# A change to a kernel

A Trainium2 kernel in raw Bass. Each change is traced through the code before it is run; then its result is given, and at the end why.

## The inputs

The reference program's inputs, by name, type and shape:

~~~text
x: float32 [3125, 256]
src: int32 [53125]
dst: int32 [53125]
edge_weight: float32 [53125]
L1_gnn_W_heads: float32 [8, 64, 256]
L1_gnn_b_heads: float32 [8, 64]
L1_gnn_a_heads: float32 [8, 128]
L1_gnn_g_heads: float32 [8, 64]
L1_gnn_beta_heads: float32 [8, 64]
L1_gnn_W_out: float32 [256, 512]
L1_gnn_b_out: float32 [256]
L1_gnn_a_out: float32 [512]
L1_gnn_g_out: float32 [256]
L1_gnn_beta_out: float32 [256]
~~~

## The kernel

This version passes the check below. Parts that the changes do not touch are left out, as marked.

~~~python
import concourse.bass as bass
from concourse import mybir
from contextlib import ExitStack
F32 = mybir.dt.float32
I32 = mybir.dt.int32
BF16 = mybir.dt.bfloat16
FP16 = mybir.dt.float16
U16 = mybir.dt.uint16
ALU = mybir.AluOpType
ACT = mybir.ActivationFunctionType
AX = mybir.AxisListType
P = 128
N = 3125
C = 256
HALF = C // 2
E = 53125
HEADS, D = 8, 64
HD = HEADS * D
T = -(-N // P)
LAST = N - (T - 1) * P
COLS = 420
FULL = E // COLS
TAIL = E - FULL * COLS
GP = 2
GROUPS = (E + T * (GP * P - 1)) // (GP * P)
CHUNKS = GROUPS * GP
QUAD = 4
QUADS = CHUNKS // QUAD
UNROLL = 4
SLOTS = UNROLL * QUAD
TILE_AT = 4
ROUNDS = CHUNKS // SLOTS
W1 = HD + HEADS
W2 = C + 1
BATCH = 10
BATCHES = COLS // BATCH
CODE = 1 << 13
ACT_COLS = (3, 4, 4, 4)
CUT = (0, 14 * SLOTS, CHUNKS)
WIDEST = max(CUT[1], CHUNKS - CUT[1])
SPREAD = 52
RING = 2
FIELDS = 5 * P
SLOT_W = BATCH * (FIELDS + WIDEST) // 2
BLOCK = 5
HEAD_BLOCKS = [range(t, min(T, t + 4)) for t in range(0, T, 4)]
EPS = 1e-5
ALPHA = 0.2
GROUP = GP * P
def tiles_done(groups):
    return sum(1 for t in range(T) if (E + (t + 1) * (GROUP - 1)) // GROUP <= groups)
FIRST = next(q for q in range(QUADS) if tiles_done(2 * q + 2))
BLOCKS = [range(tiles_done(2 * q), tiles_done(2 * q + 2)) for q in range(FIRST, QUADS)]
SUMS0 = 6
HEAD_EARLY = 2
HEAD_AT = [next(q for q in range(QUADS) if tiles_done(2 * q + 2) >= HEAD_BLOCKS[n].stop) + 1 for n in range(HEAD_EARLY)]
assert HEAD_AT[-1] + 6 < QUADS
EARLY = BLOCKS[-3].stop
assert tiles_done(GROUPS) == T and all(1 <= len(b) <= 2 for b in BLOCKS) and len(BLOCKS) < 16
assert CHUNKS % SLOTS == 0 and CHUNKS <= 512 and P * COLS >= E and FULL < P and COLS % BATCH == 0
assert SLOT_W <= 12 * HD and T % BLOCK == 0 and all(c % 2 == 0 for c in CUT)
def build(nc, x, src, dst, edge_weight, W_heads, b_heads, a_heads, g_heads, beta_heads,
          W_out, b_out, a_out, g_out, beta_out, out):
    ctx = ExitStack()
    with ctx:
        def sb(name, shape, dt=F32):
            return ctx.enter_context(nc.sbuf_tensor(name, shape, dt))
        def sem(name):
            return ctx.enter_context(nc.semaphore(name))
        ctx.enter_context(nc.allow_non_contiguous_dma(reason="small weight vectors"))
        bank = [ctx.enter_context(nc.psum_tensor(f"bank{i}", [P, 512], F32)) for i in range(8)]
        turned = [bank[i][:, 0:QUAD * P // 2].bitcast(BF16) for i in range(2)]
        table_a = nc.dram_tensor("table_a", (T * P, HALF), F32, kind="Internal").ap()
        table_b = nc.dram_tensor("table_b", (T * P, HALF), F32, kind="Internal").ap()
        table_1 = nc.dram_tensor("table_1", (T * P, W1), F32, kind="Internal").ap()
        table_2 = nc.dram_tensor("table_2", (T * P, W2), F32, kind="Internal").ap()
        iota_f = sb("iota_f", [P, 512])
        pairs_made = sb("pairs_made", [P, (P + CHUNKS) // 2])
        iota_sum, pairs_kept = bank[3][:, 0:P], bank[3][:, P:P + (P + CHUNKS) // 2]
        iota_lane, iota_chunk = pairs_kept[:, 0:P // 2].bitcast(BF16), pairs_kept[:, P // 2:].bitcast(FP16)
        row_i = sb("row_i", [P, 1], I32)
        row_f = sb("row_f", [P, 1])
        ident = sb("ident", [P, P])
        ident_bf = sb("ident_bf", [P, P], BF16)
        before = sb("before", [P, P], BF16)
        pick = sb("pick", [P, T, T], BF16)
        unsplit = sb("unsplit", [64, T], BF16)
        base_split = sb("base_split", [64, COLS], BF16)
        ones = sb("ones", [P, COLS])
        eps = sb("eps", [P, 1])
        scratch = sb("scratch", [P, 12 * HD])
        def carve(at, a, b):
            return scratch[:, at:at + a * b].rearrange("p (a b) -> p a b", a=a)
        in_tile = scratch[:, 0:T * COLS // 2].bitcast(BF16).rearrange("p (t c) -> p t c", t=T)
        msg = carve(0, 2 * QUAD, HD)
        square = carve(0, 8, HD)
        neg_exp = [bank[4 + i][:, 0:C] for i in range(4)]
        offset_row = bank[0][:, 0:C]
        final = carve(6 * HD, 4, C)
        prep = scratch[:, T * COLS // 2:T * COLS // 2 + 2 * COLS].bitcast(I32)
        ohT = scratch[:, 8 * HD:9 * HD].bitcast(BF16).rearrange("p (a b) -> p a b", a=2)
        featT = carve(10 * HD, 2, HD)
        off_by = carve(10 * HD, 2 * QUAD, P)
        scratch2 = sb("scratch2", [P, 7 * COLS])
        def row_of(n, width=COLS):
            return scratch2[:, n * COLS:n * COLS + width]
        lo_i, tile_no, pos, pos_i = row_of(0).bitcast(I32), row_of(1).bitcast(BF16)[:, 0:COLS], row_of(2), row_of(3).bitcast(I32)
        summed, base = row_of(4)[0:T, :], row_of(3)[0:T, :]
        base_i, base_part = row_of(0).bitcast(I32)[0:T, :], row_of(4).bitcast(I32)[0:T, :]
        mask_now = row_of(5, 2 * COLS).bitcast(BF16).rearrange("p (a c) -> p a c", a=4)
        s_odd, s_node = row_of(4, WIDEST), row_of(5, WIDEST)
        iota_i = row_of(2, 512).bitcast(I32)
        stage_1 = row_of(0, 4 * W1).rearrange("p (a c) -> p a c", a=4)
        stage_2 = row_of(0, 4 * W2).rearrange("p (a c) -> p a c", a=4)
        square_early = [scratch2[:, 0:2 * HD], scratch2[:, 2 * W1 + 2 * T * HEADS:2 * W1 + 2 * T * HEADS + 2 * HD]]
        at = 2 * W1
        head_mean = scratch2[:, at:at + T * HEADS].rearrange("p (t h) -> p t h", h=HEADS)
        head_var = scratch2[:, at + T * HEADS:at + 2 * T * HEADS].rearrange("p (t h) -> p t h", h=HEADS)
        xs = sb("xs", [P, T, C])
        work = sb("work", [P, T, HD])
        stats = sb("stats", [P, T, 6])
        mv = sb("mv", [P, T, 2])
        rstd = sb("rstd", [P, T])
        nbias = sb("nbias", [P, T])
        norm = work[:, :, 0:C]
        acc = {"S": work[:, :, C:C + HALF + 1], "D": work[:, :, 0:HALF + 1]}
        s_src1 = sb("s_src1", [P, T, HEADS])
        s_src2 = sb("s_src2", [P, T, 1])
        s_rest = [scratch[:, 9 * HD + i * T * HEADS:9 * HD + (i + 1) * T * HEADS].rearrange("p (t h) -> p t h", h=HEADS) for i in range(2)]
        given = sb("given", [P, 15, COLS])
        nat = {"src": given[:, 0, :].bitcast(I32), "dst": given[:, 1, :].bitcast(I32)}
        nat_w = given[:, 2, :]
        node_f = {"S": given[:, 2, :], "D": given[:, 1, :]}
        def pairs(row, dt):
            return given[:, row, :].bitcast(dt).rearrange("p (c two) -> p c two", two=2)
        row_bits, w_low, w_mid = prep[:, 0:COLS], prep[:, COLS:2 * COLS], given[:, 14, :].bitcast(I32)
        w_coded = [pairs(3, BF16), pairs(4, FP16)]
        row_coded = given[:, 5, :].bitcast(U16)[:, 0:COLS]
        lane = {"S": pairs(6, BF16), "D": pairs(10, BF16)}
        chunk = {"S": pairs(7, FP16), "D": pairs(11, FP16)}
        node_coded = {"S": pairs(8, FP16), "D": pairs(12, FP16)}
        row_mid_f = {"S": given[:, 9, :], "D": given[:, 13, :]}
# ... lines 143 to 154 left out
        def ring_field(slot, f, dt=BF16):
            a = (scratch if slot == 0 else sort_ring)[:, f * BATCH * P // 2:(f + 1) * BATCH * P // 2]
            return a.bitcast(dt).rearrange("p (j c) -> p j c", c=P)
# ... lines 158 to 170 left out
        def sum0(g):
            return bank[4 + g // 2 % 3][:, g % 2 * (HALF + 1):(g % 2 + 1) * (HALF + 1)]
        def scores1(t):
            return bank[7 if t % 2 else 1][:, 0:2 * HEADS]
        def row_slots(a, n):
            return (rows_near if a < SLOTS // 2 else rows_far)[:, a % (SLOTS // 2):a % (SLOTS // 2) + n, :]
# ... lines 177 to 182 left out
        def square_of(t):
            if t < HEAD_BLOCKS[HEAD_EARLY].start:
                return square_early[t % 4 // 2][:, t % 2 * HD:(t % 2 + 1) * HD]
            return square[:, t % 8, :]
        def square_frees(t):
            return t - 3 if t < HEAD_BLOCKS[HEAD_EARLY].start else t - 7
        def two_tiles(n, step):
            a = HEAD_BLOCKS[n].start + 2 * step
            return range(a, a + 2)
        def z_block(n, k):
            return z_rings[n % 3][:, k * HD:(k + 1) * HD]
        def exp_block(n, k):
            at = (n % 2 * 4 + k) * HD
            return given[:, :, :].rearrange("p a c -> p (a c)")[:, at:at + HD]
# ... lines 197 to 205 left out
        ah = sb("ah", [P, 4 * 2 * HEADS])
        ahT = sb("ahT", [P, 2, 2 * HEADS])
        bh_col = sb("bh_col", [P, 4])
        bah = sb("bah", [P, 2 * HEADS])
        woT = sb("woT", [P, 4, C + 2])
        ao = sb("ao", [P, 4])
        bo_col = sb("bo_col", [P, 2])
        bao = sb("bao", [P, 2])
        q_pad = sem("q_pad")
        pad_row = sem("pad_row")
        q_x = sem("q_x")
        q_edges = {k: sem(f"q_edges_{k}") for k in ("src", "dst", "w")}
        pool_chain = sem("pool_chain")
        bits_made = sem("bits_made")
        fields_made = sem("fields_made")
        masked = sem("masked")
        rows_scaled = sem("rows_scaled")
        q_weights = sem("q_weights")
        q_gains = sem("q_gains")
        iota_made = sem("iota_made")
        consts_made = sem("consts_made")
        dve_chain = sem("dve_chain")
        act_chain = sem("act_chain")
        pe_chain = sem("pe_chain")
        w_evac = sem("w_evac")
        counted = sem("counted")
        tiles_found = sem("tiles_found")
        tiles_in_row = sem("tiles_in_row")
        offsets = sem("offsets")
        acc_zeroed = sem("acc_zeroed")
        ranked = sem("ranked")
        columns_added = sem("columns_added")
        base_made = sem("base_made")
        placed_in = sem("placed_in")
        lane_ready = sem("lane_ready")
        fields_ready = sem("fields_ready")
        col_ready = sem("col_ready")
        col_free = sem("col_free")
        edges_sorted = sem("edges_sorted")
        stats_ready = sem("stats_ready")
        moments_ready = sem("moments_ready")
        std_ready = sem("std_ready")
        nb_ready = sem("nb_ready")
        normed = sem("normed")
        tab_ab = sem("tab_ab")
        tab_1 = [sem(f"tab_1{i}") for i in range(4)]
        tab_2 = [sem(f"tab_2{i}") for i in range(4)]
        gathered = [sem(f"gathered{i}") for i in range(SLOTS)]
        chunks_summed = sem("chunks_summed")
        oh_ready = {o: sem(f"oh_ready_{o}") for o in "SD12"}
        sum_ready = {o: sem(f"sum_ready_{o}") for o in "12"}
        sum_free = {o: sem(f"sum_free_{o}") for o in "SD12"}
        ohT_psum = {o: sem(f"ohT_psum_{o}") for o in "12"}
        ohT_ready = {o: sem(f"ohT_ready_{o}") for o in "12"}
        ssrc_ready = {o: sem(f"ssrc_ready_{o}") for o in "12"}
        off_made = {o: sem(f"off_made_{o}") for o in "12"}
        z_ready = {o: sem(f"z_ready_{o}") for o in "12"}
        lrelu_ready = {o: sem(f"lrelu_ready_{o}") for o in "12"}
        e_ready = {o: sem(f"e_ready_{o}") for o in "12"}
        msg_ready = {o: sem(f"msg_ready_{o}") for o in "12"}
        featT_psum = {o: sem(f"featT_psum_{o}") for o in "12"}
        featT_ready = {o: sem(f"featT_ready_{o}") for o in "12"}
        dense_psum = {o: sem(f"dense_psum_{o}") for o in "12"}
        dense_dve = {o: sem(f"dense_dve_{o}") for o in "12"}
        acc_cleared = sem("acc_cleared")
        s_split = sem("s_split")
        cols_made = sem("cols_made")
        head_sum = sem("head_sum")
        head_vars = sem("head_vars")
        head_std = sem("head_std")
        head_scales = sem("head_scales")
        head_normed = sem("head_normed")
        relu_made = sem("relu_made")
        exp_made = sem("exp_made")
        z_made = sem("z_made")
        centred = sem("centred")
        squared = sem("squared")
        square_used = sem("square_used")
        gained = sem("gained")
        offset_in_psum = sem("offset_in_psum")
        offset_added = sem("offset_added")
        exp_ready = sem("exp_ready")
        z_done = sem("z_done")
        final_ready = sem("final_ready")
        q_out = [sem(f"q_out{i}") for i in range(4)]
        rank_banks = (bank[6:8], bank[4:7])
        def batch_after(step):
            return (step + 1) * BATCHES // SPREAD - 1 if step < SPREAD and (step + 1) * BATCHES // SPREAD > step * BATCHES // SPREAD else None
        def part_beside(phase, step):
            if phase == 0 and step >= CUT[1] // QUAD:
                return 2, "D", 0, batch_after(step - CUT[1] // QUAD)
            return (1, "S", 1, batch_after(step)) if phase == 0 else (3, "D", 1, batch_after(step))
        def tile_numbers(engine, o, at, n):
            return nc.values_load_multi_w_load_instructions(
                group_tile[o][0:1, bass.ds(at, n)], engines=[engine], min_val=0, max_val=T - 1,
                skip_runtime_bounds_check_because="clamped to T - 1 when made")[1]
        block = ctx.enter_context(nc.Block())
        @block.sync
        def _(sp):
            sp.wait_ge(q_pad, 3)
            for k, d, a in (("src", src, nat["src"]), ("dst", dst, nat["dst"]), ("w", edge_weight, nat_w)):
                sp.dma_start(a[0:FULL, :], d[0:FULL * COLS].rearrange("(p c) -> p c", c=COLS)).then_inc(q_edges[k], 16)
                sp.dma_start(a[FULL:FULL + 1, 0:TAIL], d[FULL * COLS:E][None, :]).then_inc(q_edges[k], 16)
            sp.wait_ge(pad_row, 1)
            sp.dma_start(xs[:, 0:T - 1, :], x[0:(T - 1) * P, :].rearrange("(t p) c -> p t c", p=P)).then_inc(q_x, 16)
            sp.dma_start(xs[0:LAST, T - 1, :], x[(T - 1) * P:N, :]).then_inc(q_x, 16)
            sp.dma_start(wh[:, :, :], W_heads.rearrange("(k q) d f -> (q d) k f", q=2)).then_inc(q_weights, 16)
            sp.wait_ge(q_pad, 4)
            for q in range(2):
                for s in range(2):
                    sp.dma_start(ah[D * q:D * q + D, q + HEADS * s:q + HEADS * s + 18 * 3 + 1:18],
                                 a_heads.rearrange("(k q) (s d) -> q s d k", q=2, s=2)[q, s]).then_inc(q_weights, 16)
            sp.dma_start(bh_col[:, :], b_heads.rearrange("(k q) d -> (q d) k", q=2)).then_inc(q_weights, 16)
            sp.dma_start(wo[:, :, :], W_out.rearrange("(k p) f -> p k f", p=P)).then_inc(q_weights, 16)
            sp.dma_start(ao[:, :], a_out.rearrange("(a p) -> p a", p=P)).then_inc(q_weights, 16)
            sp.dma_start(bo_col[:, :], b_out.rearrange("(k p) -> p k", p=P)).then_inc(q_weights, 16)
            sp.wait_ge(normed, T)
            for table, half in ((table_a, 0), (table_b, 1)):
                sp.dma_start(table.rearrange("(t p) c -> p t c", p=P),
                             work[:, :, half * HALF:(half + 1) * HALF]).then_inc(tab_ab, 16)
            sp.wait_ge(edges_sorted, 4)
            sp.dma_start(bias["1"], b_heads.rearrange("h d -> (h d)").partition_broadcast(P)).then_inc(q_gains, 16)
            sp.dma_start(bias["2"], b_out.partition_broadcast(P)).then_inc(q_gains, 16)
            sp.dma_start(cols[:, 0:4], g_heads.rearrange("(k q) d -> (q d) k", q=2)).then_inc(q_gains, 16)
            sp.dma_start(cols[:, 4:8], beta_heads.rearrange("(k q) d -> (q d) k", q=2)).then_inc(q_gains, 16)
            sp.dma_start(go[:, :], g_out.partition_broadcast(P)).then_inc(q_gains, 16)
            sp.dma_start(betao[:, :], beta_out.partition_broadcast(P)).then_inc(q_gains, 16)
            for o, table, width, landed in (("1", table_1, W1, tab_1), ("2", table_2, W2, tab_2)):
                for t in range(T):
                    sp.wait_ge(dense_dve[o], t + 1)
                    sp.dma_start(table[t * P:(t + 1) * P, :], (stage_1 if o == "1" else stage_2)[:, t % 4, 0:width]).then_inc(landed[t % 4], 16)
            for t in range(T):
                n = P if t < T - 1 else LAST
                sp.wait_ge(final_ready, t + 1)
                sp.dma_start(out[t * P:t * P + n, :], final[0:n, t % 4, :]).then_inc(q_out[t % 4], 16)
            for k in range(4):
                sp.wait_ge(q_out[k], 16 * ((T + 3 - k) // 4))
        @block.gpsimd
        def _(pool):
            nc.gpsimd.iota(iota_i[:, :], pattern=[[1, 512]], base=0, channel_multiplier=0).then_inc(iota_made, 1)
            nc.gpsimd.iota(row_i[:, :], pattern=[[0, 1]], base=0, channel_multiplier=1).then_inc(iota_made, 1)
            nc.gpsimd.memset(xs[:, T - 1, :], 0.0).then_inc(pad_row, 1)
            def gather(table, to, order, c):
                nc.gpsimd.indirect_dma_start(
                    out=to, out_offset=None, in_=table[:, :],
                    in_offset=bass.IndirectOffsetOnAxis(ap=s_idx[order][:, c:c + 1], axis=0),
                ).then_inc(gathered[c % SLOTS], 16)
            def gather_layer0(phase, order, table):
                for c in range(CHUNKS):
                    if c in CUT:
                        pool.wait_ge(edges_sorted, phase * 2 + CUT.index(c) + 1)
                    pool.wait_ge(chunks_summed, phase * CHUNKS + c + 1)
                    gather(table, rows0[:, c % SLOTS, 0:HALF], order, c)
            def gather_layer1(o, table, width):
                for c in range(CHUNKS):
                    if c >= SLOTS and o == "1":
                        pool.wait_ge(msg_ready[o], c + 1 - SLOTS)
                    elif c >= SLOTS:
                        pool.wait_ge(sum_ready[o], (c - SLOTS) // GP + 1)
                    gather(table, row_slots(c % SLOTS, 1)[:, 0, 0:width], "S", c)
            linked = [0]
            def link(ins):
                linked[0] += 1
                ins.then_inc(pool_chain, 1)
                pool.wait_ge(pool_chain, linked[0])
            g = nc.gpsimd
            def both(a):
                return a.unsqueeze(2).to_broadcast([P, COLS, 2])
            def weight_codes():
                g.tensor_copy(pairs(3, U16), nat_w.bitcast(U16).rearrange("p (c two) -> p c two", two=2)[:, :, 1:2].to_broadcast([P, COLS, 2]))
                pool.wait_ge(bits_made, 1)
                g.tensor_scalar(pairs(4, U16), both(w_low), float(CODE), None, ALU.add)
                link(g.tensor_scalar(w_mid, w_mid, float(CODE + 16), None, ALU.add))
            def index_fields(o, n, other):
                pool.wait_ge(bits_made, n)
                link(g.tensor_scalar(node_coded[o].bitcast(U16), both(other), float(CODE), None, ALU.add))
                g.tensor_copy(node_f[o], node_coded[o][:, :, 0])
                link(g.tensor_tensor(row_bits, row_bits, w_mid, ALU.add))
                link(g.tensor_copy(row_coded, row_bits))
                g.tensor_copy(row_mid_f[o], row_coded.bitcast(FP16)).then_inc(fields_made, 1)
            pool.wait_ge(q_edges["w"], 32)
            weight_codes()
            index_fields("S", 1, nat["dst"])
            pool.wait_ge(lane_ready, 3)
            for t in range(0, T, BLOCK):
                nc.gpsimd.memset(work[:, t:t + BLOCK, C:HD], 0.0).then_inc(acc_zeroed, 1)
            index_fields("D", 2, nat["src"])
            pool.wait_ge(tab_ab, 32)
            nc.gpsimd.memset(acc["D"], 0.0).then_inc(acc_zeroed, 1)
            gather_layer0(0, "S", table_a)
            gather_layer0(1, "D", table_b)
            def clear(o, t, width):
                n = next(n for n, b in enumerate(BLOCKS if o == "1" else HEAD_BLOCKS) if t in b)
                pool.wait_ge(featT_psum[o], n + 1 if o == "1" else 4 * (n + 1))
                nc.gpsimd.memset(work[:, t, 0:width], 0.0).then_inc(acc_cleared, 1)
            for t in range(T):
                clear("1", t, HD)
            for k in range(4):
                pool.wait_ge(tab_1[k], 16 * ((T + 3 - k) // 4))
            gather_layer1("1", table_1, W1)
            for n in range(HEAD_EARLY, len(HEAD_BLOCKS) + 3):
                if 2 <= n < len(HEAD_BLOCKS) + 2:
                    pool.wait_ge(head_scales, n - 1)
# ... lines 409 to 422 left out
            for t in range(T):
                pool.wait_ge(z_done, t + 1)
                if t >= 4:
                    pool.wait_ge(q_out[t % 4], 16 * (t // 4))
                nc.gpsimd.tensor_tensor(final[:, t % 4, :], work[:, t, 0:C], xs[:, t, :], ALU.add).then_inc(final_ready, 1)
        @block.scalar
        def _(act):
            def place_fields(part, o, b):
                n = part * BATCHES + b
                act.wait_ge(lane_ready, n + 1)
                for j in range(BATCH):
                    c = b * BATCH + j
                    last = nc.scalar.activation(oh_row[n % RING][:, j, :], oh_lane[n % RING][:, j, :], ACT.Copy,
                                                scale=row_mid_f[o][:, c:c + 1])
                    if j < ACT_COLS[part]:
                        last = nc.scalar.activation(oh_node[n % RING][:, j, :], oh_lane[n % RING][:, j, :], ACT.Copy,
                                                    scale=node_f[o][:, c:c + 1])
                last.then_inc(fields_ready, 1)
            def scale_rows(o, phase, q):
                for k in range(QUAD):
                    c, slot = q * QUAD + k, (q * QUAD + k) % SLOTS
                    act.wait_ge(gathered[slot], 16 * (phase * ROUNDS + c // SLOTS + 1))
                    nc.scalar.activation(rows0[:, slot, 0:HALF], rows0[:, slot, 0:HALF], ACT.Copy,
                                         scale=s_w[o][:, c:c + 1]).then_inc(rows_scaled, 1)
            def normalise(t):
                nc.scalar.activation(norm[:, bass.ds(t, 1), :].rearrange("p t c -> p (t c)"), xs[:, bass.ds(t, 1), :].rearrange("p t c -> p (t c)"),
                                     ACT.Relu, bias=nbias[:, bass.ds(t, 1)], scale=rstd[:, bass.ds(t, 1)]).then_inc(normed, 1)
            act.wait_ge(pe_chain, 1)
# ... lines 451 to 455 left out
            nc.scalar.copy(bah[:, :], bank[5][:, 0:16])
            nc.scalar.copy(bao[:, :], bank[5][:, 16:18]).then_inc(w_evac, 1)
            act.wait_ge(fields_made, 1)
            for b in range(BATCHES):
# ... lines 460 to 466 left out
            def block_features(n):
                act.wait_ge(featT_psum["1"], n + 1)
                if n >= 2:
                    act.wait_ge(dense_psum["1"], BLOCKS[n - 2].stop)
                w = C * len(BLOCKS[n])
                nc.scalar.copy(featT[:, n % 2, 0:w], bank[0][:, 0:w]).then_inc(featT_ready["1"], 1)
# ... lines 473 to 485 left out
            for o, phase in (("S", 0), ("D", 1)):
                for q in range(QUADS):
                    scale_rows(o, phase, q)
                    part, po, h, b = part_beside(phase, q)
                    if b is not None:
                        place_fields(part, po, b)
                    if phase:
                        beside_rows(q)
            for q in range(QUADS, QUADS + 5):
                beside_rows(q)
            def head_square(t):
                act.wait_ge(centred, t + 1)
                if square_frees(t) > 0:
                    act.wait_ge(square_used, square_frees(t))
                nc.scalar.activation(square_of(t), work[:, t, :], ACT.Square).then_inc(squared, 1)
            def beside_heads(q):
                for n in range(HEAD_EARLY):
                    if 0 <= q - HEAD_AT[n] - 3 < 2:
                        for t in two_tiles(n, q - HEAD_AT[n] - 3):
                            head_square(t)
            def attend(o):
# ... lines 507 to 518 left out
                def transposed(q, u):
                    act.wait_ge(ohT_psum[o], q + 1)
                    nc.scalar.activation(ohT[:, u % 2, :], turned[u % 2], ACT.Copy).then_inc(ohT_ready[o], 1)
                def weights(q, u):
                    act.wait_ge(lrelu_ready[o], q + 1)
                    nc.scalar.activation(e_att[:, u % 2, 0:QUAD * heads], lrelu[:, u % 2, 0:QUAD * heads], ACT.Exp,
                                         scale=-1.0).then_inc(e_ready[o], 1)
                def turn(i):
                    for u in range(UNROLL):
                        q = i * UNROLL + u
                        if not isinstance(i, int) or q + 1 < QUADS:
                            weights(i * UNROLL + (u + 1), u + 1)
                        if not isinstance(i, int) or q + 2 < QUADS:
                            transposed(i * UNROLL + (u + 2), u)
                        if not isinstance(i, int) or q + 3 < QUADS:
                            if not isinstance(i, int) or q >= 1:
                                act.wait_ge(sum_ready[o], i * (2 * UNROLL) + 2 * u)
# ... lines 536 to 548 left out
            def elu_exponential(t):
                e = neg_exp[t % 4]
                act.wait_ge(offset_added, t + 1)
                if t >= 4:
                    act.wait_ge(z_done, t - 3)
                nc.scalar.activation(e, work[:, t, 0:C], ACT.Relu, scale=-1.0).then_inc(act_chain, 1)
                act.wait_ge(act_chain, t + 1)
                nc.scalar.activation(e, e, ACT.Exp, scale=-1.0).then_inc(exp_ready, 1)
# ... lines 557 to 572 left out
            def head_deviations(n):
                a, b = HEAD_BLOCKS[n].start, HEAD_BLOCKS[n].stop
                act.wait_ge(head_vars, n + 1)
                nc.scalar.activation(head_var[:, a:b, :], head_var[:, a:b, :], ACT.Sqrt, bias=eps[:, :], scale=1.0 / D).then_inc(head_std, 1)
            act.wait_ge(cols_made, 1)
            for n in range(HEAD_EARLY):
                head_deviations(n)
            for n in range(HEAD_EARLY, len(HEAD_BLOCKS) + 2):
                if n < len(HEAD_BLOCKS):
                    for t in HEAD_BLOCKS[n]:
                        head_square(t)
                if HEAD_EARLY < n <= len(HEAD_BLOCKS):
                    head_deviations(n - 1)
                if n >= 2:
                    head_features(n - 2)
            attend("2")
            nc.scalar.copy(offset_row, betao[:, :]).then_inc(offset_in_psum, 1)
            for a, b in ((0, EARLY), (EARLY, T)):
                act.wait_ge(moments_ready, 2 * T + b)
                nc.scalar.activation(rstd[:, a:b], mv[:, a:b, 1], ACT.Sqrt, bias=eps[:, :]).then_inc(std_ready, 1)
            for t in range(T):
                elu_exponential(t)
        @block.tensor
        def _(pe):
            def count_columns(n, t, mask):
                pe.wait_ge(masked, n * T + t + 1)
                nc.tensor.matmul(bank[6][0:T, 0:COLS], pick[:, t, :], mask, start=(t == 0), stop=(t == T - 1)).then_inc(counted, 1)
            def tile_totals(n):
                pe.wait_ge(columns_added, n + 1)
                nc.tensor.matmul(bank[6][:, COLS:COLS + T], summed[:, COLS - 1:COLS].to_broadcast([T, P]), ident[0:T, 0:T],
                                 start=True, stop=True).then_inc(offsets, 1)
            def rank_tile(n, t, mask):
                if t == 0:
                    pe.wait_ge(base_made, n + 1)
                if n == 1:
                    pe.wait_ge(masked, 2 * T + t + 1)
                if t >= len(rank_banks[n]):
                    pe.wait_ge(placed_in, n * T + t + 1 - len(rank_banks[n]))
                to = rank_banks[n][t % len(rank_banks[n])][:, 0:COLS]
                nc.tensor.matmul(to, before[:, :], mask, start=True, stop=False)
                nc.tensor.matmul(to, unsplit[:, t:t + 1].to_broadcast([64, P]), base_split[:, :], start=False, stop=True).then_inc(ranked, 1)
            def tile_row(n):
                pe.wait_ge(tiles_found, n + 1)
                pe.wait_ge(placed_in, (n + 1) * T)
                for j in range(2):
                    last = nc.tensor.matmul(bank[5][0:1, j * P:(j + 1) * P], tile_of[:, j:j + 1], ident[:, :],
                                            start=True, stop=True)
                last.then_inc(tiles_in_row, 1)
            pe.wait_ge(consts_made, 1)
            for t in range(T):
                count_columns(0, t, in_tile[:, t, :])
            tile_totals(0)
            pe.wait_ge(q_weights, 16 * 9)
            for k in range(4):
                for m in range(2):
                    nc.tensor.transpose(bank[m][:, k * P:(k + 1) * P], wh[:, k, m * P:(m + 1) * P], ident[:, :])
            for k in range(2):
                for m in range(4):
                    b = bank[2 + m // 2][:, (m % 2) * C + k * P:(m % 2) * C + (k + 1) * P]
                    nc.tensor.transpose(b, wo[:, k, m * P:(m + 1) * P], ident[:, :])
            for m in range(2):
                for k in range(4):
                    nc.tensor.matmul(bank[4][:, m * 16:m * 16 + 16], wh[:, k, m * P:(m + 1) * P],
                                     ah[:, k * 16:(k + 1) * 16], start=(k == 0), stop=(k == 3))
            for m in range(4):
                for k in range(2):
                    nc.tensor.matmul(bank[4][:, 32 + 2 * m:34 + 2 * m], wo[:, k, m * P:(m + 1) * P],
                                     ao[:, k:k + 3:2], start=(k == 0), stop=(k == 1))
            for k in range(4):
                nc.tensor.matmul(bank[5][:, 0:16], bh_col[:, k:k + 1].to_broadcast([P, P]), ah[:, k * 16:(k + 1) * 16],
                                 start=(k == 0), stop=(k == 3))
            for k in range(2):
                last = nc.tensor.matmul(bank[5][:, 16:18], bo_col[:, k:k + 1].to_broadcast([P, P]), ao[:, k:k + 3:2],
                                        start=(k == 0), stop=(k == 1))
            last.then_inc(pe_chain, 1)
            def place(part, h, b):
                n, at, to = part * BATCHES + b, CUT[h], CUT[h + 1]
                if b == 0 and part >= 2:
                    pe.wait_ge(edges_sorted, part - 1)
                pe.wait_ge(col_ready, n + 1)
                pe.wait_ge(fields_ready, n + 1)
                for j in range(BATCH):
                    start, stop = b == 0 and j == 0, b == BATCHES - 1 and j == BATCH - 1
                    chunks = oh_chunk[n % RING][:, j, 0:to - at]
                    for f, w_bank in enumerate((bank[0], bank[7])):
                        nc.tensor.matmul(w_bank[:, at:to], oh_w[n % RING][f][:, j, :], chunks, start=start, stop=stop)
                    nc.tensor.matmul(bank[1][:, at:to], oh_node[n % RING][:, j, :], chunks, start=start, stop=stop)
                    last = nc.tensor.matmul(bank[2][:, at:to], oh_row[n % RING][:, j, :], chunks, start=start, stop=stop)
                last.then_inc(col_free, 1)
            def sum_rows(o, phase, q):
                pe.wait_ge(oh_ready[o], q + 1)
                for k in range(QUAD):
                    c = q * QUAD + k
                    g, slot = c // GP, c % SLOTS
                    if k == 0:
                        pe.wait_ge(sum_free[o], g + QUAD // GP)
                    pe.wait_ge(rows_scaled, phase * CHUNKS + c + 1)
                    nc.tensor.matmul(sum0(g), oh[:, slot, :], rows0[:, slot, :],
                                     start=(k % GP == 0), stop=(k % GP == GP - 1)).then_inc(chunks_summed, 1)
            for t in range(T):
                rank_tile(0, t, in_tile[:, t, :])
            pe.wait_ge(w_evac, 1)
            tile_row(0)
            for b in range(BATCHES):
                for t in range(2 * b, min(T, 2 * b + 2)):
                    count_columns(1, t, mask_now[:, t % 4, :])
                if b == 14:
                    tile_totals(1)
                for t in range(2 * (b - 16), min(T, 2 * (b - 15))) if b >= 16 else ():
                    rank_tile(1, t, mask_now[:, t % 4, :])
                if b == 31:
                    tile_row(1)
                place(0, 0, b)
            def block_dense(n):
                pe.wait_ge(featT_ready["1"], n + 1)
                for t in BLOCKS[n]:
                    at = (t - BLOCKS[n].start) * C
                    if t >= 2:
                        pe.wait_ge(dense_dve["1"], t - 1)
                    for k in range(2):
                        nc.tensor.matmul(bank[2 + t % 2][:, 0:HD], featT[:, n % 2, at + k * P:at + (k + 1) * P], whT[:, k, :],
                                         start=(k == 0), stop=(k == 1))
                    for k in range(2):
                        last = nc.tensor.matmul(scores1(t), featT[:, n % 2, at + k * P:at + (k + 1) * P], ahT[:, k, :],
                                                start=(k == 0), stop=(k == 1))
                    last.then_inc(dense_psum["1"], 1)
            def block_transposes(n):
                pe.wait_ge(normed, T + BLOCKS[n].stop)
                if n >= 1:
                    pe.wait_ge(featT_ready["1"], n)
                for t in BLOCKS[n]:
                    at = (t - BLOCKS[n].start) * C
                    for k in range(2):
                        last = nc.tensor.transpose(bank[0][:, at + k * P:at + (k + 1) * P], norm[:, t, k * P:(k + 1) * P], ident[:, :])
                last.then_inc(featT_psum["1"], 1)
            def beside_rows(q):
                n = q - FIRST - 4
                if 0 <= n - 1 < len(BLOCKS):
                    block_dense(n - 1)
                if 0 <= n < len(BLOCKS):
                    block_transposes(n)
            for o, phase in (("S", 0), ("D", 1)):
                for q in range(QUADS):
                    sum_rows(o, phase, q)
                    part, po, h, b = part_beside(phase, q)
                    if b is not None:
                        place(part, h, b)
                    if phase:
                        beside_rows(q)
            for q in range(QUADS, QUADS + 5):
                beside_rows(q)
            def head_transposes(n):
                pe.wait_ge(head_normed, HEAD_BLOCKS[n].stop)
                for k in range(4):
                    if n >= 1:
                        pe.wait_ge(featT_ready["2"], 4 * (n - 1) + k + 1)
                    for t in HEAD_BLOCKS[n]:
                        j = t - HEAD_BLOCKS[n].start
                        last = nc.tensor.transpose(bank[k][:, j * P:(j + 1) * P], work[:, t, k * P:(k + 1) * P], ident[:, :])
                    last.then_inc(featT_psum["2"], 1)
            def head_dense(n):
                pe.wait_ge(z_made, 4 * n + 4)
                for t in HEAD_BLOCKS[n]:
                    j = t - HEAD_BLOCKS[n].start
                    if t >= 4:
                        pe.wait_ge(dense_dve["2"], t - 3)
                    for k in range(4):
                        last = nc.tensor.matmul(bank[4 + t % 4][:, 0:C + 2], z_block(n, k)[:, j * P:(j + 1) * P], woT[:, k, :],
                                                start=(k == 0), stop=(k == 3))
                    last.then_inc(dense_psum["2"], 1)
            def dense_2():
                for n in range(len(HEAD_BLOCKS) + 1):
                    if n < len(HEAD_BLOCKS):
                        head_transposes(n)
                    if n >= 1:
                        head_dense(n - 1)
            def attend(o):
                heads, width = (HEADS, HD) if o == "1" else (1, C)
                def transposed(q, u):
                    pe.wait_ge(oh_ready[o], q + 1)
                    for k in range(QUAD):
                        upper = oh[:, u % UNROLL * QUAD + k, :].bitcast(BF16)[:, 1:2 * P:2]
                        last = nc.tensor.transpose(turned[u % 2][:, k * P:(k + 1) * P], upper, ident_bf[:, :])
                    last.then_inc(ohT_psum[o], 1)
                def source_scores(q, u, tiles):
                    pe.wait_ge(ohT_ready[o], q + 1)
                    if q == 0:
                        pe.wait_ge(s_split, int(o))
                    for k in range(QUAD):
                        for f in range(3):
                            last = nc.tensor.matmul(bank[2 + u % 2][:, k * heads:(k + 1) * heads], ohT[:, u % 2, k * P:(k + 1) * P],
                                                    s_parts[:, f, bass.ds(tiles[k // 2], 1), 0:heads].rearrange("p t h -> p (t h)"),
                                                    start=(f == 0), stop=(f == 2))
                    last.then_inc(ssrc_ready[o], 1)
# ... lines 767 to 780 left out
                def turn(i):
                    n = 2 * UNROLL if not isinstance(i, int) or i < ROUNDS - 1 else 2 * UNROLL - 2
                    tiles = tile_numbers(mybir.EngineType.PE, "S", i * (2 * UNROLL) + (TILE_AT + 2), n)
                    for u in range(UNROLL):
                        q = i * UNROLL + u
                        if not isinstance(i, int) or q + 1 < QUADS:
                            source_scores(i * UNROLL + (u + 1), u + 1, tiles[2 * u:2 * u + 2])
                        if not isinstance(i, int) or q + 2 < QUADS:
                            transposed(i * UNROLL + (u + 2), u + 2)
                        sums(q, u)
# ... lines 791 to 803 left out
        def _(dve):
            v = nc.vector
            linked = [0]
            def link(ins):
                linked[0] += 1
                ins.then_inc(dve_chain, 1)
                dve.wait_ge(dve_chain, linked[0])
# ... lines 811 to 841 left out
            def tile_statistics(t):
                v.bn_stats(stats[:, bass.ds(t, 1), :].rearrange("p t c -> p (t c)"),
                           xs[:, bass.ds(t, 1), :].rearrange("p t c -> p (t c)")).then_inc(stats_ready, 1)
            def tile_moments(t, before):
                dve.wait_ge(stats_ready, t + (before + 1))
                v.bn_aggr(mv[:, t, :], stats[:, t, :]).then_inc(moments_ready, 1)
            def scales(n, a, b):
                dve.wait_ge(std_ready, n + 1)
                link(v.reciprocal(rstd[:, a:b], rstd[:, a:b]))
                v.scalar_tensor_tensor(out=nbias[:, a:b], in0=mv[:, a:b, 0], scalar=-1.0, in1=rstd[:, a:b],
                                       op0=ALU.mult, op1=ALU.mult).then_inc(nb_ready, 1)
            def at_t(a, t):
                return a[:, bass.ds(t, 1), :].rearrange("p t c -> p (t c)")
            def split_key(key):
                link(v.tensor_scalar(lo_i[:, :], key, 7, None, ALU.logical_shift_right))
                link(v.tensor_copy(tile_no, lo_i[:, :]))
            def weight_bits():
                w = nat_w.bitcast(I32)
                v.tensor_scalar(w_low, w, (1 << 12) - 1, None, ALU.bitwise_and)
                v.tensor_scalar(w_mid, w, 12, 15, ALU.logical_shift_right, ALU.bitwise_and)
            def index_bits(key):
                v.tensor_scalar(row_bits, key, P - 1, 4, ALU.bitwise_and, ALU.logical_shift_left).then_inc(bits_made, 1)
            def mask_tile(t, mask):
                v.tensor_scalar(mask, tile_no, float(t), None, ALU.is_equal).then_inc(masked, 1)
            def add_columns(n):
                dve.wait_ge(counted, T * (n + 1))
                v.tensor_tensor_scan(summed, ones[0:T, :], bank[6][0:T, 0:COLS], 0.0, ALU.mult, ALU.add).then_inc(columns_added, 1)
# ... lines 869 to 889 left out
            def set_positions(n, t, mask):
                dve.wait_ge(ranked, n * T + t + 1)
                if t > 0:
                    dve.wait_ge(placed_in, n * T + t)
                v.copy_predicated(pos[:, :], mask.bitcast(U16), rank_banks[n][t % len(rank_banks[n])][:, 0:COLS]).then_inc(placed_in, 1)
            def group_tiles(n):
                for j in range(2):
                    link(v.tensor_scalar(on_row[:, :], cap_sum[:, :], group_no[:, j:j + 1], 0.0, ALU.is_le, ALU.add,
                                         accum_out=tile_of[:, j:j + 1]))
                v.tensor_scalar(tile_of[:, :], tile_of[:, :], float(T - 1), None, ALU.min).then_inc(tiles_found, 1)
            def chunks_and_lanes(o, n):
                dve.wait_ge(placed_in, (n + 1) * T)
                link(v.tensor_copy(pos_i[:, :], pos[:, :]))
                link(v.tensor_scalar(lo_i[:, :], pos_i[:, :], P - 1, None, ALU.bitwise_and))
                link(v.tensor_copy(lane[o], lo_i[:, :].unsqueeze(2).to_broadcast([P, COLS, 2])))
                link(v.tensor_scalar(lo_i[:, :], pos_i[:, :], 7, None, ALU.logical_shift_right))
                link(v.tensor_copy(chunk[o], lo_i[:, :].unsqueeze(2).to_broadcast([P, COLS, 2])))
                dve.wait_ge(tiles_in_row, n + 1)
                v.tensor_copy(group_tile[o][0:1, TILE_AT:], bank[5][0:1, 0:GROUPS])
# ... lines 909 to 911 left out
                def two(a):
                    return a.rearrange("p j (c two) -> p j c two", two=2)
                def along(a, w, skip=0):
                    return a[:, b * BATCH + skip:(b + 1) * BATCH, :].unsqueeze(2).to_broadcast([P, BATCH - skip, w // 2, 2])
                def across(a, w):
                    return a.rearrange("p (c two) -> p c two", two=2).unsqueeze(1).to_broadcast([P, BATCH, w // 2, 2])
# ... lines 918 to 940 left out
            def one_hots(o, phase, q):
                dve.wait_ge(chunks_summed, phase * CHUNKS + q * QUAD + QUAD)
                v.tensor_tensor(oh[:, q * QUAD % SLOTS:q * QUAD % SLOTS + QUAD, :],
                                (iota_f[:, 0:P] if phase and q >= FIRST else iota_sum).unsqueeze(1).to_broadcast([P, QUAD, P]),
                                s_lo[o][:, q * QUAD:(q + 1) * QUAD].unsqueeze(2).to_broadcast([P, QUAD, P]),
                                ALU.is_equal).then_inc(oh_ready[o], 1)
            def add_group(o, acc, tile, g, psum, banks):
                dve.wait_ge(sum_free[o], g + banks)
                a = acc[:, bass.ds(tile, 1), :].rearrange("p t c -> p (t c)")
                v.tensor_add(a, a, psum).then_inc(sum_free[o], 1)
            def add_sums(o, phase, q, tiles):
                dve.wait_ge(chunks_summed, SLOTS + phase * CHUNKS + QUAD * (q + 1))
                for j in range(2):
                    g = q * 2 + j
                    add_group(o, acc[o], tiles[j], g, sum0(g), SUMS0)
            def layer0(o, phase, between):
                one_hots(o, phase, 0)
                for q in range(QUADS + 2):
                    if q % 4 == 0:
                        tiles = tile_numbers(mybir.EngineType.DVE, o, TILE_AT + 2 * q - 4, min(8, GROUPS + 4 - 2 * q))
                    if q + 1 < QUADS:
                        one_hots(o, phase, q + 1)
                    if q >= 2:
# ... lines 964 to 970 left out
            def degrees(o, a, b):
                link(v.tensor_tensor(rdeg[:, a:b, :], acc[o][:, a:b, HALF:HALF + 1], ones[:, a:b].unsqueeze(2), ALU.max))
                link(v.reciprocal(rdeg[:, a:b, :], rdeg[:, a:b, :]))
            def add_means(o, half, a, b):
                mean = acc[o][:, a:b, 0:HALF]
                link(v.tensor_tensor(mean, mean, rdeg[:, a:b, :].to_broadcast([P, b - a, HALF]), ALU.mult))
                link(v.tensor_tensor(half[:, a:b, :], half[:, a:b, :], mean, ALU.add))
# ... lines 978 to 991 left out
            split_key(nat["dst"])
            dve.wait_ge(q_x, 32)
            dve.wait_ge(fields_made, 1)
            dve.wait_ge(w_evac, 1)
            v.tensor_copy(iota_sum, iota_f[:, 0:P])
            link(v.tensor_copy(pairs_kept, pairs_made[:, :]))
# ... lines 998 to 1038 left out
            def block_means(n):
                for t in BLOCKS[n]:
                    last = v.scalar_tensor_tensor(out=xs[:, t, HALF:C], in0=acc["D"][:, t, 0:HALF], scalar=rdeg[:, t, :],
                                                  in1=xs[:, t, HALF:C], op0=ALU.mult, op1=ALU.add)
                link(last)
            def block_rows(n):
                a, b = BLOCKS[n].start, BLOCKS[n].stop
                dve.wait_ge(sum_free["D"], SUMS0 + 2 * (FIRST + n + 1))
                degrees("D", a, b)
                block_means(n)
                for t in BLOCKS[n]:
                    tile_statistics(t)
                for t in BLOCKS[n]:
                    tile_moments(t, T)
            def beside_rows(q):
# ... lines 1054 to 1056 left out
                if q >= 60 and q % 4 == 0 and (q - 60) // 4 < T // BLOCK:
                    t = (q - 60) // 4 * BLOCK
                    add_means("S", xs[:, :, 0:HALF], t, t + BLOCK)
                n = q - FIRST - 2
                if n == 0:
# ... lines 1062 to 1070 left out
            for n in range(4):
                beside_rows(QUADS + 2 + n)
            def beside_sums(q):
                n = q - FIRST - 2
# ... lines 1075 to 1085 left out
            def per_head(a):
                return a.rearrange("p (h d) -> p h d", h=HEADS)
            def head_sums(tiles):
                for t in tiles:
                    last = v.tensor_reduce(head_mean[:, t, :], per_head(work[:, t, :]), AX.X, ALU.add)
                link(last)
            def head_means(n):
                a, b = HEAD_BLOCKS[n].start, HEAD_BLOCKS[n].stop
                v.tensor_scalar(head_mean[:, a:b, :], head_mean[:, a:b, :], 1.0 / D, None, ALU.mult).then_inc(head_sum, 1)
            def head_centre(n, tiles):
                dve.wait_ge(head_sum, n + 1)
                for t in tiles:
                    v.tensor_tensor(per_head(work[:, t, :]), per_head(work[:, t, :]),
                                    head_mean[:, t, :].unsqueeze(2).to_broadcast([P, HEADS, D]), ALU.subtract).then_inc(centred, 1)
            def head_squares(tiles):
                for t in tiles:
                    dve.wait_ge(squared, t + 1)
                    v.tensor_reduce(head_var[:, t, :], per_head(square_of(t)), AX.X, ALU.add).then_inc(square_used, 1)
            def head_variances(n):
                head_squares(HEAD_BLOCKS[n])
                dve.wait_ge(square_used, HEAD_BLOCKS[n].stop)
                dve.sem_inc(head_vars, 1)
            def head_scale(n):
                a, b = HEAD_BLOCKS[n].start, HEAD_BLOCKS[n].stop
                dve.wait_ge(head_std, n + 1)
                v.reciprocal(head_var[:, a:b, :], head_var[:, a:b, :]).then_inc(head_scales, 1)
            def beside_heads(q):
                for n in reversed(range(HEAD_EARLY)):
                    step = q - HEAD_AT[n]
                    if 0 <= step < 2:
                        dve.wait_ge(sum_free["1"], 4 + 2 * HEAD_AT[n])
                        head_sums(two_tiles(n, step))
                        if step == 1:
# ... lines 1119 to 1126 left out
            def attend(o):
# ... lines 1128 to 1161 left out
                def add_groups(q, u, tiles):
                    for j in range(2):
                        dve.wait_ge(sum_ready[o], q * 2 + (j + 1))
                        add_group(o, acc, tiles[j], q * 2 + j, bank[4 + u % 2 * 2 + j][:, 0:width], 4)
                def turn(i):
                    tiles = tile_numbers(mybir.EngineType.DVE, "S", i * (2 * UNROLL) + (TILE_AT - 2), 2 * UNROLL)
                    for u in range(UNROLL):
                        q, static = i * UNROLL + u, isinstance(i, int)
                        messages(q, u)
                        if not static or q + 1 < QUADS:
                            scores(i, i * UNROLL + (u + 1), u + 1)
                        if not static or q >= 1:
# ... lines 1174 to 1183 left out
                if o == "1":
                    for n in range(HEAD_EARLY):
                        head_scale(n)
                add_groups(QUADS - 1, UNROLL - 1, tile_numbers(mybir.EngineType.DVE, "S", TILE_AT + GROUPS - 2, 2))
            v.tensor_scalar(cols_neg, cols, -1.0, None, ALU.mult).then_inc(cols_made, 1)
            dve.wait_ge(acc_cleared, T)
# ... lines 1190 to 1192 left out
            def head_elu(n):
                w = P * len(HEAD_BLOCKS[n])
                for k in range(4):
                    dve.wait_ge(exp_made, 4 * n + k + 1)
                    z = z_block(n, k)[:, 0:w]
                    v.scalar_tensor_tensor(out=z, in0=exp_block(n, k)[:, 0:w], scalar=-1.0, in1=z, op0=ALU.add, op1=ALU.max).then_inc(z_made, 1)
            for n in range(HEAD_EARLY, len(HEAD_BLOCKS) + 4):
                if 2 + HEAD_EARLY <= n < len(HEAD_BLOCKS) + 2:
                    head_scale(n - 2)
                if n < len(HEAD_BLOCKS):
                    head_sums(HEAD_BLOCKS[n])
                    head_means(n)
                if HEAD_EARLY < n <= len(HEAD_BLOCKS):
                    head_variances(n - 1)
                if 3 <= n < len(HEAD_BLOCKS) + 3:
# ... lines 1208 to 1215 left out
            def finish(t):
                dve.wait_ge(exp_ready, t + 1)
                y = work[:, t, 0:C]
                v.scalar_tensor_tensor(out=y, in0=neg_exp[t % 4], scalar=-1.0, in1=y, op0=ALU.add, op1=ALU.max).then_inc(z_done, 1)
            for q in range(QUADS, QUADS + 3):
                beside_sums(q)
            dve.wait_ge(offset_in_psum, 1)
# ... lines 1223 to 1233 left out
_INS = ["x", "src", "dst", "edge_weight", "L1_gnn_W_heads", "L1_gnn_b_heads", "L1_gnn_a_heads", "L1_gnn_g_heads",
        "L1_gnn_beta_heads", "L1_gnn_W_out", "L1_gnn_b_out", "L1_gnn_a_out", "L1_gnn_g_out", "L1_gnn_beta_out"]
def kernel(**inputs):
# ... lines 1237 to 1242 left out
    for name in _INS:
        a = _np.ascontiguousarray(inputs[name])
        arrays[f"in_{name}"] = a
        args.append(nc.dram_tensor(f"in_{name}", a.shape, _mybir.dt.from_np(a.dtype), kind="ExternalInput").ap())
    args.append(nc.dram_tensor("out_x", (N, C), _mybir.dt.float32, kind="ExternalOutput").ap())
# ... lines 1248 to 1250 left out
~~~

## The check

Each version is built for the chip and then run in the instruction-level simulator with its race detector on. The run must end, and the outputs must be finite and agree with the reference within bounds. A version can fail by a data race, a semaphore race, a deadlock, NaN or inf, wrong values, a read of memory that it has not written, or a refusal by the build. The simulator fills memory that was never written with NaN and refuses most reads of bytes that still belong to an earlier tile. The race detector takes semaphore waits and drains, with what follows from them, as order. Queue order serves between TensorE's matmuls and transposes, except in the row-tile case below; on another engine it does not order a compute instruction's write after an earlier compute instruction's read, whatever the distance. It also counts as data races, when nothing orders them, two engines on one PSUM bank and 32-partition quadrant, reads included; two matmuls from different row tiles of one tiling mode into one bank and quadrant; and two Pool instructions in which different Q7 cores both read or both write the same 16 partitions, the cores being counted from each operand's start partition. A wait on an engine's compute instruction covers its earlier compute instructions. Most reads of SBUF or PSUM bytes last written under another tensor's name are refused, padding included.

## Change 1, to the kernel above

~~~diff
--- before.py
+++ after.py
@@ -52,9 +52,9 @@
 FIRST = next(q for q in range(QUADS) if tiles_done(2 * q + 2))
 BLOCKS = [range(tiles_done(2 * q), tiles_done(2 * q + 2)) for q in range(FIRST, QUADS)]
 SUMS0 = 6
-HEAD_EARLY = 2
+HEAD_EARLY = 3
 HEAD_AT = [next(q for q in range(QUADS) if tiles_done(2 * q + 2) >= HEAD_BLOCKS[n].stop) + 1 for n in range(HEAD_EARLY)]
-assert HEAD_AT[-1] + 6 < QUADS
+assert HEAD_AT[-1] + 6 <= QUADS
 EARLY = BLOCKS[-3].stop
 assert tiles_done(GROUPS) == T and all(1 <= len(b) <= 2 for b in BLOCKS) and len(BLOCKS) < 16
 assert CHUNKS % SLOTS == 0 and CHUNKS <= 512 and P * COLS >= E and FULL < P and COLS % BATCH == 0
@@ -288,7 +288,7 @@
         z_done = sem("z_done")
         final_ready = sem("final_ready")
         q_out = [sem(f"q_out{i}") for i in range(4)]
-        rank_banks = (bank[6:8], bank[4:7])
+        rank_banks = (bank[6:8] + bank[4:6], bank[4:7])
         def batch_after(step):
             return (step + 1) * BATCHES // SPREAD - 1 if step < SPREAD and (step + 1) * BATCHES // SPREAD > step * BATCHES // SPREAD else None
         def part_beside(phase, step):
@@ -306,9 +306,6 @@
             for k, d, a in (("src", src, nat["src"]), ("dst", dst, nat["dst"]), ("w", edge_weight, nat_w)):
                 sp.dma_start(a[0:FULL, :], d[0:FULL * COLS].rearrange("(p c) -> p c", c=COLS)).then_inc(q_edges[k], 16)
                 sp.dma_start(a[FULL:FULL + 1, 0:TAIL], d[FULL * COLS:E][None, :]).then_inc(q_edges[k], 16)
-            sp.wait_ge(pad_row, 1)
-            sp.dma_start(xs[:, 0:T - 1, :], x[0:(T - 1) * P, :].rearrange("(t p) c -> p t c", p=P)).then_inc(q_x, 16)
-            sp.dma_start(xs[0:LAST, T - 1, :], x[(T - 1) * P:N, :]).then_inc(q_x, 16)
             sp.dma_start(wh[:, :, :], W_heads.rearrange("(k q) d f -> (q d) k f", q=2)).then_inc(q_weights, 16)
             sp.wait_ge(q_pad, 4)
             for q in range(2):
@@ -319,6 +316,9 @@
             sp.dma_start(wo[:, :, :], W_out.rearrange("(k p) f -> p k f", p=P)).then_inc(q_weights, 16)
             sp.dma_start(ao[:, :], a_out.rearrange("(a p) -> p a", p=P)).then_inc(q_weights, 16)
             sp.dma_start(bo_col[:, :], b_out.rearrange("(k p) -> p k", p=P)).then_inc(q_weights, 16)
+            sp.wait_ge(pad_row, 1)
+            sp.dma_start(xs[:, 0:T - 1, :], x[0:(T - 1) * P, :].rearrange("(t p) c -> p t c", p=P)).then_inc(q_x, 16)
+            sp.dma_start(xs[0:LAST, T - 1, :], x[(T - 1) * P:N, :]).then_inc(q_x, 16)
             sp.wait_ge(normed, T)
             for table, half in ((table_a, 0), (table_b, 1)):
                 sp.dma_start(table.rearrange("(t p) c -> p t c", p=P),
@@ -670,8 +670,9 @@
                     nc.tensor.matmul(sum0(g), oh[:, slot, :], rows0[:, slot, :],
                                      start=(k % GP == 0), stop=(k % GP == GP - 1)).then_inc(chunks_summed, 1)
             for t in range(T):
+                if t == 2:
+                    pe.wait_ge(w_evac, 1)
                 rank_tile(0, t, in_tile[:, t, :])
-            pe.wait_ge(w_evac, 1)
             tile_row(0)
             for b in range(BATCHES):
                 for t in range(2 * b, min(T, 2 * b + 2)):
~~~

### Trace

1. The diff, hunk by hunk.
 - `HEAD_EARLY` goes 2 to 3 and the assert becomes `HEAD_AT[-1] + 6 <= QUADS`. This touches `HEAD_AT`, `square_of`, `square_frees`, and every loop bounded by `HEAD_EARLY` on Pool, ACT and DVE.
 - `rank_banks[0]` becomes banks 6, 7, 4, 5.
 - The two `xs` loads, with `pad_row`, move behind the weight loads; `q_x`.
 - PE waits on `w_evac` at t == 2 of the first ranking instead of after it.

2. Constants. T = 25, GROUPS = 59500 // 256 = 232, CHUNKS = 464, QUADS = 116. `tiles_done(g)` = g - 207 from 208 on, so FIRST = 103. HEAD_BLOCKS has 7 entries: 0-3, 4-7, 8-11, and so on to 24. HEAD_AT becomes [106, 108, 110]. The assert gives 116 <= 116, which holds, so it does not stop the build.

3. Does PE overwrite banks 4 and 5 before ACT has evacuated them? For t = 0 and 1 the banks are 6 and 7. At t = 2 `pe.wait_ge(w_evac, 1)` comes before the matmul into bank 4. The increment sits on the last copy `nc.scalar.copy(bao[:, :], bank[5][:, 16:18])`, and a wait on it covers ACT's earlier copies. ACT needs only `pe_chain` >= 1 there, which was issued earlier on PE, so no cycle arises.

4. Is a ranking bank reused too soon? At t = 4, `placed_in` >= 0 + 4 + 1 - 4 = 1, meaning bank 6 has been read for tile 0. At t = 24, `placed_in` >= 21 covers tile 20, also on bank 6. DVE indexes `rank_banks[n][t % len(rank_banks[n])]` by the same formula. `tile_row(0)` writes bank 5 only after `placed_in` >= 25. That holds.

5. Moved `xs` loads. Nine weight DMAs still precede PE's `q_weights` >= 144. The loads still follow `pad_row`, which orders them after the Pool memset of the last tile, and DVE still takes `q_x` >= 32. SP's only waits before them are `q_pad` and `pad_row`. No new cycle appears in the printed lines.

6. Early squares. Tiles 8 to 11 now use `square_early` by t % 4. `square_frees(8)` = 5 waits for tile 4, the previous user of that slot. ACT's steps fall on q = 113 and 114, inside 116. DVE's steps after the sums are in left-out lines of `beside_heads`, so whether they end at q = 115 cannot be read.

7. DVE late loop, n from 3 to 10. `head_scale(n - 2)` runs for n = 5 to 8, blocks 3 to 6; blocks 0 to 2 are scaled inside `attend`. `head_sums` covers 3 to 6. `if 3 <= n < len(HEAD_BLOCKS) + 3` still starts at n = 3, its first value, so that branch loses no trip.

8. ACT late loop: `for n in range(HEAD_EARLY, len(HEAD_BLOCKS) + 2)` ending in `if n >= 2: head_features(n - 2)`. Before, n = 2 to 8 gave blocks 0 to 6. Now n = 3 to 8 gives blocks 1 to 6. Who calls `head_features(0)`? The preceding printed loop runs only `head_deviations` for 0, 1, 2. The trip n = 2 supplied block 0 in the old version, and the range has lost it.

9. The Pool loop has the same form: `for n in range(HEAD_EARLY, len(HEAD_BLOCKS) + 3)` with `if 2 <= n < len(HEAD_BLOCKS) + 2: pool.wait_ge(head_scales, n - 1)`. The trip n = 2, with wait value 1 for block 0, is gone; the first is n = 3 with value 2. Its body is left out, so what it writes is not claimed.

10. Consequence. PE's `dense_2` still runs n = 0 to 7. `head_transposes(0)` waits `head_normed` >= 4. If it passes, `head_transposes(1)` waits at k = 0 for `featT_ready["2"]` >= 1, the count for block 0, before it issues any block 1 transpose. `head_features` itself is partly left out. By its name and the PE and DVE waits it is the consumer of `featT_psum["2"]` and the source of `featT_ready["2"]` and `exp_made`.
 With its first call for block 1, ACT needs block 1's transposes, while PE needs block 0's features. Independently, DVE's `head_elu` waits `exp_made` up to 4 * 6 + 3 + 1 = 28, and six calls of four would give 24.

11. Weighing. The bank change, the moved loads and the early squares close on printed lines, apart from unseen `beside_heads` steps. The lost trip n = 2 on ACT and Pool is independent of timing: block 0 never gets its features, and PE, ACT and DVE wait for each other in the dense phase of the heads. The forecast is a deadlock.

Verdict before the run: it deadlocks (chance of passing: 4 in 100).

### Result

The version deadlocked.

~~~text
DeadlockException: Deadlock detected!
simulate(): machine quiescent with 76 timeline(s) still parked — deadlock:
  core 0 I-133: parked on SemWait { wait: SyncWait { sync_type: semaphore, id: 197, ant_name: Some("dense_dve_2"), wait_mode: sem_ge_imm, wait_value: Some(1), wait_reg: None }, receive_overhead_ns: 0 }
  core 0 I-13807: parked on SemWait { wait: SyncWait { sync_type: semaphore, id: 191, ant_name: Some("featT_psum_2"), wait_mode: sem_ge_imm, wait_value: Some(5), wait_reg: None }, receive_overhead_ns: 8 }
[cut]
~~~

## Trying a fix

Steps 8 to 10 found it. `featT_psum_2` >= 5 = 4 * 1 + 1 is likely ACT's first wait for block 1; `dense_dve_2` >= 1 is SP's. The rest is cut. A repair must restore trip n = 2 on ACT and Pool without squaring block 2 again.

~~~diff
--- before.py
+++ after.py
@@ -404,5 +404,5 @@
                 pool.wait_ge(tab_1[k], 16 * ((T + 3 - k) // 4))
             gather_layer1("1", table_1, W1)
-            for n in range(HEAD_EARLY, len(HEAD_BLOCKS) + 3):
+            for n in range(2, len(HEAD_BLOCKS) + 3):
                 if 2 <= n < len(HEAD_BLOCKS) + 2:
                     pool.wait_ge(head_scales, n - 1)
@@ -578,6 +578,6 @@
             for n in range(HEAD_EARLY):
                 head_deviations(n)
-            for n in range(HEAD_EARLY, len(HEAD_BLOCKS) + 2):
-                if n < len(HEAD_BLOCKS):
+            for n in range(2, len(HEAD_BLOCKS) + 2):
+                if HEAD_EARLY <= n < len(HEAD_BLOCKS):
                     for t in HEAD_BLOCKS[n]:
                         head_square(t)
~~~

ACT again makes the features of blocks 0 to 6, giving 28 counts for `head_elu`, and Pool again takes `head_scales` >= 1. Block 2 is squared only early. ACT getting past its deviations suggests the early variances all ran. Left are Pool's unseen body, if it also works on block n, and races hidden by the deadlock. A pass is likely. Chance of passing: 84 in 100.

The patched version failed with a data race.

~~~text
RaceCondition: Single-core race (core 0)
READ(work) without proper synchronization with prior op WRITE(work) which is Pool instruction #1449, but this READ is only synchronized with Pool instructions through #1448.
Prior Instruction I-5889 :  PL TensorTensor wait:S[head_sum]>=3 out=[dt.float32@work_set+4096:[[12800, 128], [1, 512]]] in=[dt.float32@work_set+4096:[[12800, 128], [1, 512]], dt.float32@scratch2_set+1104:[[2940, 128], [1, 8], [0, 64]]] op=AluOpType.subtract  update:S[centred]++1
Current Instruction I-5912 :  PL TensorTensor wait:S[head_scales]>=3 out=[dt.float32@work_set+4096:[[12800, 128], [1, 512]]] in=[dt.float32@work_set+4096:[[12800, 128], [1, 512]], dt.float32@scratch2_set+1304:[[2940, 128], [1, 8], [0, 64]]] op=AluOpType.mult  update:S[head_normed]++1
~~~

### A second try, on top of the first

The first patch fell short: the deadlock is gone, but Pool's trip n = 2 also centres block 2. I-5889 waits `head_sum` >= 3, that is n + 1, and subtracts at `work_set+4096` = 8 * 512, tile 8, which DVE likely centred early already. I-5912 waits `head_scales` >= 3 and multiplies the tile by `scratch2_set+1304` = 1040 + 200 + 8 * 8, its row of `head_var`. `head_scales` 3 follows the early squares, not this second centring, so the read is unordered; `centred` is also overcounted and tile 8 centred twice. Setting Pool's range to start at 2 set it off. A repair must scale block 0 without centring block 2. The centring is in left-out lines, so block 0 gets printed multiplies before the loop, which returns to `HEAD_EARLY`. ACT's guarded loop stays.

~~~diff
--- before.py
+++ after.py
@@ -404,5 +404,10 @@
                 pool.wait_ge(tab_1[k], 16 * ((T + 3 - k) // 4))
             gather_layer1("1", table_1, W1)
-            for n in range(2, len(HEAD_BLOCKS) + 3):
+            for n in range(HEAD_EARLY - 2):
+                pool.wait_ge(head_scales, n + 1)
+                for t in HEAD_BLOCKS[n]:
+                    rows = work[:, t, :].rearrange("p (h d) -> p h d", h=HEADS)
+                    nc.gpsimd.tensor_tensor(rows, rows, head_var[:, t, :].unsqueeze(2).to_broadcast([P, HEADS, D]), ALU.mult).then_inc(head_normed, 1)
+            for n in range(HEAD_EARLY, len(HEAD_BLOCKS) + 3):
                 if 2 <= n < len(HEAD_BLOCKS) + 2:
                     pool.wait_ge(head_scales, n - 1)
~~~

Pool scales block 0 on `head_scales` >= 1, then the loop scales block 1 and centres block 3. `head_normed` gains four for block 0, so PE's wait for 4 is met, and `centred` gets one count per tile again. The added multiplies copy the form the message shows. The risks are that left-out lines divide the scaling otherwise, or that a later race was hidden. A pass is likely. Chance of passing: 85 in 100.

The patched version passed the check.

The run confirms that block 0 had lost its late work on ACT and Pool; the patch cures that and keeps the whole change. "A repair must restore trip n = 2 on ACT and Pool" is false: Pool's loop starts at 3. The first try guessed at Pool's left-out body. The run after it stopped at the race, so it did not by itself show that the deadlock was gone; the last run does. DVE's `3 <= n` would lose a trip at `HEAD_EARLY = 4`. No hunk was tested alone, and the patched version was not run on a chip.

## Why change 1 failed

Every block needs each late stage once on the engine that does it, and a count that nobody raises is never met. This follows from the code and the race message: the late loops on ACT and Pool mix work on block n, which starts at `HEAD_EARLY`, with work on block n - 2, which starts at 0. With `HEAD_EARLY = 2` both began on the trip n = 2, which protected these lines.

The first try showed the other side of the rule: an earlier start also brings block n's work forward, for a block whose early share was already done. A semaphore wait orders a read after a write only if an increment that the wait must have counted is ordered after that write. The increment for block 2 came from the early chain, so it covered no second centring.

A chip would hang on the missing trip as well: the Trainium skill's page on debugging hangs names unsatisfiable semaphore waits as a cause. This was not run there.

The trace in hindsight. The forecast was right. Step 8 decided it, by counting ACT's trips; step 10 followed the missing call to the circular wait.

Step 8 took the late loop as the only caller of `head_features(0)`, and step 10 inferred the semaphores of `head_features` from its name, both over partly left-out code. Step 9 rightly claimed nothing about Pool's hidden body; the first try did rely on it, and the race showed that this body also centres block n.

The patched version keeps three early blocks, the four ranking banks, the later `xs` loads and the `w_evac` wait at t == 2, so the doubts of steps 3 to 6 are settled for the simulator, the one over `beside_heads` included.

To carry over. When a constant that sets a loop's start is raised, run the first trip of every loop using it on every engine, and check that conditions with fixed numbers inside, such as `n >= 2`, still reach block 0. Before starting a loop earlier again, check what else its body does on the added trip.
